# A change to a kernel

A Trainium2 kernel in raw Bass. Each change is traced through the code before it is run; then its result is given, and at the end why.

## The inputs

The reference program's inputs, by name, type and shape:

~~~text
x: float32 [32, 256, 256]
ctx_1024: float32 [32, 120, 256]
fside_BxSxS2_0: float32 [32, 256, 120]
mask_BxSxS2_ik1: int32 [32, 256, 120]
L0_attn_Wq: float32 [256, 1024]
L0_attn_Wk: float32 [256, 256]
L0_attn_Wv: float32 [256, 256]
L0_attn_Wo: float32 [1024, 256]
L0_attn_Wvg: float32 [256, 256]
L0_attn_bvg: float32 [256]
L0_attn_Wog: float32 [256, 1024]
L0_attn_bog: float32 [1024]
L0_attn_Wqi: float32 [256, 256]
L0_attn_Wki: float32 [256, 64]
L0_attn_Wwi: float32 [256, 4]
L0_attn_bi: float32 [4]
L0_xattn_wq_k: float32 [256, 256]
L0_xattn_wq_b: float32 [256]
L0_xattn_wk_k: float32 [256, 256]
L0_xattn_wk_b: float32 [256]
L0_xattn_wv_k: float32 [256, 256]
L0_xattn_wv_b: float32 [256]
L0_xattn_wo_k: float32 [256, 256]
L0_xattn_wo_b: float32 [256]
L0_ffn_gate_weight: float32 [8, 256]
L0_ffn_e_score_correction_bias: float32 [8]
L0_ffn_gate_proj: float32 [8, 128, 256]
L0_ffn_up_proj: float32 [8, 128, 256]
L0_ffn_down_proj: float32 [8, 256, 128]
~~~

## The kernel

This version passes the check below. Parts that the changes do not touch are left out, as marked.

~~~python
from contextlib import ExitStack
import numpy as np
import concourse.bass as bass
from concourse import mybir
F = mybir.dt.float32
R = mybir.dt.float32r
I32 = mybir.dt.int32
ALU = mybir.AluOpType
ACT = mybir.ActivationFunctionType
B, L, C = 32, 256, 256
P = 128
T = L // P
CT = C // P
H, G, D = 16, 4, 64
RG = H // G
HI = 4
KSEL = 64
SCALE = D ** -0.5
# ... lines 19 to 24 stand in the diff
ROT = RG * D + D
ST = RG * 2 * D + 3 * D
HT = H * D // P
O_IDX = 0
O_PJ = O_IDX + CT * NIDX
O_VG = O_PJ + CT * G * NPJ
O_OG = O_VG + CT * G * D
O_WO = O_OG + CT * H * D
N_W1 = O_WO + HT * C
K_BVG = 0
K_BI = K_BVG + G * D
K_BOG = K_BI + HI
N_K1 = K_BOG + HT
PRODUCTS = (("h", "h"), ("h", "l"), ("l", "h"))
class Fills:
# ... lines 40 to 42 left out
    def bank(self, name):
        return self.banks[self.at[name][0]]
    def wait_free(self, eng, name):
        b, n = self.at[name]
        if n:
            eng.wait_ge(self.free[b], n)
    def wait_full(self, eng, name):
        b, n = self.at[name]
        eng.wait_ge(self.full[b], n + 1)
    def wait_drained(self, eng, name):
        b, n = self.at[name]
        eng.wait_ge(self.free[b], n + 1)
    def filled(self, ins, name):
# ... lines 56 to 90 stand in the diff
            return ctx.enter_context(nc.sbuf_tensor("s_" + name, shape, dt))
        sems = []
        def sem(name):
            sems.append(keep.enter_context(nc.semaphore("s_" + name)))
            return sems[-1]
# ... lines 96 to 101 stand in the diff
        stats, mv = sb("stats", [P, T, 6]), sb("mv", [P, T, 2])
        var, rstd, nt = sb("var", [P, T]), sb("rstd", [P, T]), sb("nt", [P, T])
# ... lines 104 to 115 stand in the diff
        g1t = sb("g1t", [P, HT, L])
        t1, t2, rs = sb("t1", [P, T, ROT]), sb("t2", [P, T, ROT]), sb("rs", [P, T, ROT])
# ... lines 118 to 129 stand in the diff
        x1b = sb("x1b", [P, T, C])
        psb = [ctx.enter_context(nc.psum_tensor(f"s_ps{i}", [P, 512], F)) for i in range(8)]
        full, free = [sem(f"full{i}") for i in range(8)], [sem(f"free{i}") for i in range(8)]
        s_own = {e: sem("own_" + e) for e in ("dve", "pool")}
        arrive, fetched = sem("arrive"), sem("fetched")
        guess, rstd_ready, xn_ready = sem("guess"), sem("rstd_ready"), sem("xn_ready")
# ... lines 136 to 147 stand in the diff
        const_in, split = sem("const_in"), sem("split")
        stage_in = [sem("stage_in0"), sem("stage_in1")]
        xin_in, xres_in, stored = sem("xin_in"), sem("xres_in"), sem("stored")
        w_hi = sem("w_hi")
        first, last = in_iteration[0].num, in_iteration[-1].num
        assert last - first == len(in_iteration) - 1
        def fills(attend, prepare):
            b, a = [], []
# ... lines 156 to 162 stand in the diff
        def iterations(eng, body):
            def meet(n):
                eng.drain().then_inc(arrive, 1)
                eng.wait_ge(go, n)
                eng.sem_inc(passed, 1)
# ... lines 168 to 177 left out
        CH = 1024
        stage = [sm[:, :, :, :].rearrange("p a b c -> p (a b c)"),
                 pr[:, :, :, :].rearrange("p a b c -> p (a b c)")]
        chunks = [(o, min(CH, N_W1 - o)) for o in range(0, N_W1, CH)]
        block = ctx.enter_context(nc.Block())
        @block.sync
        def _(sp):
            sp.dma_start(xin[:, :, :], x[0].rearrange("(t p) c -> p t c", p=P)).then_inc(xin_in, 16)
            for n, (o, m) in enumerate(chunks):
                if n >= 2:
                    sp.wait_ge(split, n - 1)
                sp.dma_start(stage[n % 2][:, 0:m], w1[:, o:o + m]).then_inc(stage_in[n % 2], 16)
            sp.dma_start(cst[:, :], k1).then_inc(const_in, 16)
            sp.dma_start(cs[:, :, :, :], rope).then_inc(const_in, 16)
            sp.dma_start(idn[:, :], ident).then_inc(const_in, 16)
            def rows(t, b):
                return t[bass.ds(b, 1)].rearrange("o (t p) c -> p (o t) c", p=P)
            def body(b, attend, prepare, fetch):
                it = b + 1
                if attend:
                    sp.dma_start(xres[:, :, :], rows(x, b)).then_inc(xres_in, 16)
                if prepare and fetch:
                    sp.wait_ge(xn_ready, T)
                    sp.dma_start(xin[:, :, :], rows(x, b + 2)).then_inc(xin_in, 16)
                if attend:
# ... lines 203 to 209 stand in the diff
                    sp.sem_inc(fetched, 1)
                sp.wait_ge(arrive, 4)
                sp.sem_clear(range(first, last + 1))
                sp.sem_inc(go, 1)
            PRIME = 1
# ... lines 215 to 224 left out
        def _(pool):
            own = [0]
            def link(ins):
                own[0] += 1
                ins.then_inc(s_own["pool"], 1)
                pool.wait_ge(s_own["pool"], own[0])
            pool.wait_ge(const_in, 48)
            def body(b, attend, prepare, fetch):
                own[0] = 0
                fb, fa = fills(attend, prepare)
                for s in self_stages(attend, prepare):
                    kind, a = s[0], s[1:]
                    if kind == "a_norm":
                        pool.wait_ge(guess, 1)
                        for n in range(3):
                            link(nc.gpsimd.tensor_tensor(nt[:, :], rstd[:, :], rstd[:, :], ALU.mult))
                            link(nc.gpsimd.tensor_tensor(nt[:, :], nt[:, :], var[:, :], ALU.mult))
                            link(nc.gpsimd.tensor_scalar(nt[:, :], nt[:, :], -0.5, 1.5, ALU.mult, ALU.add))
                            i = nc.gpsimd.tensor_tensor(rstd[:, :], rstd[:, :], nt[:, :], ALU.mult)
                            if n < 2:
# ... lines 245 to 279 stand in the diff
            for n, (o, m) in enumerate(chunks):
# ... lines 281 to 286 stand in the diff
                    kind, a = s[0], s[1:]
                    if kind == "a_xt":
                        fa.wait_full(act, s)
                        if attend:
                            fb.wait_full(act, ("b_pj", 0, 1))
                            act.wait_ge(xct_ready, 2)
                        nc.scalar.activation(xnt["h"][:, :, :], fa.bank(s)[:, :].rearrange("p (c l) -> p c l", l=L),
                                             ACT.Copy).then_inc(xnt_hi, 1)
                    elif kind == "a_ix":
                        t, = a
                        fa.wait_full(act, s)
                        ps = fa.bank(s)
                        hs = ist[:, t, 0:HI * 2 * D].rearrange("p (h s d) -> p h s d", s=2, d=D)
                        ks = ist[:, t, HI * 2 * D:ST].rearrange("p (s d) -> p s d", d=D)
# ... lines 301 to 307 stand in the diff
                        fa.drained(nc.scalar.activation(iqt[:, 2 * j:2 * j + 2, :],
                                   fa.bank(s)[:, :].rearrange("p (h l) -> p h l", l=L), ACT.Copy), s)
                    elif kind == "a_ikx":
                        fa.wait_full(act, s)
                        fa.drained(nc.scalar.activation(ikt[:, :, :],
# ... lines 313 to 340 stand in the diff
                        fb.drained(nc.scalar.activation(kt[:, g % 2, :, :],
                                   fb.bank(s)[:, :].rearrange("p (h l) -> p h l", l=L), ACT.Copy), s)
                    elif kind == "b_qx":
                        g, j = a
                        fb.wait_full(act, s)
                        fb.drained(nc.scalar.activation(qt[:, g % 2, 2 * j:2 * j + 2, :],
                                   fb.bank(s)[:, :].rearrange("p (h l) -> p h l", l=L), ACT.Copy), s)
                    elif kind == "b_e":
                        u, = a
                        act.wait_ge(nm_ready, u + 1)
                        if u >= 2:
                            fb.wait_full(act, ("b_t", u - 2, 1))
                        for h in range(RG):
                            ins = nc.scalar.activation(pr[:, u % 2, h, :], sm[:, u % 2, h, :], ACT.Exp,
                                                       bias=nm[:, u % 2, h:h + 1], scale=SCALE,
                                                       accum_out=rsum[:, u % 2, h:h + 1])
                        ins.then_inc(exp_done, 1)
                    elif kind == "b_t":
                        u, j = a
# ... lines 360 to 366 stand in the diff
            own = [0]
            def link(ins):
                own[0] += 1
                ins.then_inc(s_own["dve"], 1)
                dve.wait_ge(s_own["dve"], own[0])
            for n, (o, m) in enumerate(chunks):
                dve.wait_ge(w_hi, n + 1)
# ... lines 374 to 379 stand in the diff
                fb, fa = fills(attend, prepare)
                for s in self_stages(attend, prepare):
                    kind, a = s[0], s[1:]
                    if kind == "a_norm":
# ... lines 384 to 392 left out
                        nc.vector.tensor_scalar(rstd[:, :].bitcast(I32), nt[:, :].bitcast(I32), -1.0, float(MAGIC),
                                                ALU.mult, ALU.add).then_inc(guess, 1)
                    elif kind == "a_xn":
                        dve.wait_ge(rstd_ready, 1)
                        for t in range(T):
                            nc.vector.tensor_scalar(xn[:, t, :], xin[:, t, :], mv[:, t, 0:1], rstd[:, t:t + 1],
                                                    ALU.subtract, ALU.mult).then_inc(xn_ready, 1)
                    elif kind == "a_xt":
                        dve.wait_ge(xnt_hi, 1)
                        fa.drained(nc.vector.tensor_tensor(xnt["l"][:, :, :],
                                   fa.bank(s)[:, :].rearrange("p (c l) -> p c l", l=L),
                                   xnt["h"][:, :, :].bitcast(F), ALU.subtract), s)
                    elif kind == "a_ix":
                        t, = a
                        dve.wait_ge(ist_hi, t + 1)
                        ps = fa.bank(s)
                        hs = ist[:, t, 0:HI * 2 * D].rearrange("p (h s d) -> p h s d", s=2, d=D)
                        ks = ist[:, t, HI * 2 * D:ST].rearrange("p (s d) -> p s d", d=D)
                        nc.vector.tensor_tensor(hs[:, :, 1, :], ps[:, 0:HI * D].rearrange("p (h d) -> p h d", d=D),
                                                hs[:, :, 0, :].bitcast(F), ALU.subtract)
                        fa.drained(nc.vector.tensor_tensor(ks[:, 1, :], ps[:, HI * D:HI * D + D],
# ... lines 414 to 423 stand in the diff
                                ins = nc.vector.scalar_tensor_tensor(score[:, t, :], sig[:, j, i, :], wt,
                                                                     score[:, t, :], ALU.mult, ALU.add)
                            if i == 0:
                                link(ins)
# ... lines 428 to 439 stand in the diff
                                                      cst[:, K_BVG:K_BVG + G * D].unsqueeze(1).broadcast_to([P, T, G * D]),
                                                      ALU.add)
                        fb.drained(ins, s)
                    elif kind == "b_pj":
# ... lines 444 to 446 left out
                        if g:
                            dve.wait_ge(summed, n - 1)
                        ps = fb.bank(s)
                        r5 = ps[:, 0:ROT].rearrange("p (h s d) -> p h s d", s=2, d=D // 2)
                        o5 = t2[:, t, :].rearrange("p (h s d) -> p h s d", s=2, d=D // 2)
                        nc.vector.tensor_tensor(t1[:, t, :].rearrange("p (h d) -> p h d", d=D),
                                                ps[:, 0:ROT].rearrange("p (h d) -> p h d", d=D),
                                                cs[:, t, 0, :].unsqueeze(1).broadcast_to([P, RG + 1, D]), ALU.mult)
                        nc.vector.tensor_tensor(o5, r5[:, :, ::-1, :],
                                                cs[:, t, 1, :].rearrange("p (s d) -> p s d", s=2).unsqueeze(1)
# ... lines 457 to 465 stand in the diff
                        fb.wait_full(dve, s)
                        if u >= 2 and j == 0:
                            dve.wait_ge(exp_done, u - 1)
                        for i in range(2):
                            h = 2 * j + i
                            ins = nc.vector.tensor_tensor_reduce(
                                out=sm[:, u % 2, h, :], in0=fb.bank(s)[:, i * L:(i + 1) * L], in1=mb[:, t, :],
                                scale=1.0, scalar=LOWEST, op0=ALU.add, op1=ALU.max, accum_out=mx[:, u % 2, h:h + 1])
                        fb.drained(ins, s)
                        if j == 1:
                            fb.wait_drained(dve, s)
                            nc.vector.tensor_scalar(nm[:, u % 2, :], mx[:, u % 2, :], -SCALE, None, ALU.mult)\
                                .then_inc(nm_ready, 1)
                    elif kind == "b_n":
# ... lines 480 to 511 stand in the diff
            pe.wait_ge(split, len(chunks))
# ... lines 513 to 524 stand in the diff
            def body(b, attend, prepare, fetch):
                fb, fa = fills(attend, prepare)
                for s in self_stages(attend, prepare):
                    kind, a = s[0], s[1:]
                    if kind == "a_xt":
                        pe.wait_ge(xn_ready, T)
                        fa.wait_free(pe, s)
# ... lines 532 to 536 left out
                    elif kind == "a_ix":
                        t, = a
                        fa.wait_drained(pe, ("a_xt",))
                        fa.wait_free(pe, s)
                        fa.filled(project(fa.bank(s)[:, 0:NIDX], lambda k, c: xnt[k][:, c, t * P:(t + 1) * P],
                                          weight(O_IDX, NIDX, 0, NIDX), CT), s)
                    elif kind == "a_iqx":
                        j, = a
                        for t in range(T):
                            fa.wait_drained(pe, ("a_ix", t))
                        fa.wait_free(pe, s)
# ... lines 548 to 554 left out
                    elif kind == "a_ikx":
                        fa.wait_free(pe, s)
# ... lines 557 to 561 left out
                    elif kind == "a_si":
                        t, j = a
                        fa.wait_drained(pe, ("a_ikx",))
                        fa.wait_drained(pe, ("a_iqx", j))
                        fa.wait_free(pe, s)
# ... lines 567 to 583 left out
                    elif kind == "b_pj":
                        g, t = a
                        src = xct if g else xnt
                        if g:
                            pe.wait_ge(xct_ready, 2)
# ... lines 589 to 591 left out
                    elif kind == "b_kx":
                        g, = a
                        pe.wait_ge(stacked, T * (g + 1))
# ... lines 595 to 600 left out
                    elif kind == "b_qx":
# ... lines 602 to 608 left out
                        fb.filled(ins, s)
                    elif kind == "b_s":
                        u, j = a
                        g, t = u // T, u % T
                        fb.wait_drained(pe, ("b_kx", g))
                        fb.wait_drained(pe, ("b_qx", g, j))
                        fb.wait_free(pe, s)
                        for i in range(2):
                            for k in range(2):
                                ins = mm(fb.bank(s)[:, i * L:(i + 1) * L], qt[:, g % 2, 2 * j + i, t * P:(t + 1) * P],
# ... lines 619 to 650 stand in the diff
HPT = P // DX
HC = 4
XSCALE = DX ** -0.5
NEG = 1.0e9
E, I = 8, 128
NGRP, TOPG, TOPK = 4, 2, 2
GSZ = E // NGRP
O_XQ = 0
O_XK = O_XQ + CT * C
O_XV = O_XK + CT * C
# ... lines 661 to 703 left out
def cross_and_feed(nc, keep, x1, ctxt, gp, mask, out, w2, k2, ident, batches=B):
    with ExitStack() as ctx:
        def sb(name, shape, dt=F):
            return ctx.enter_context(nc.sbuf_tensor("x_" + name, shape, dt))
        sems = []
        def sem(name):
            sems.append(keep.enter_context(nc.semaphore("x_" + name)))
            return sems[-1]
        wh, wl = sb("wh", [P, N_W2], R), sb("wl", [P, N_W2], R)
        w = {"h": wh, "l": wl}
        cst = sb("cst", [P, N_K2])
        idn = sb("idn", [P, P])
# ... lines 716 to 724 left out
        xnt = {k: sb("xnt" + k, [P, CT, L], R) for k in "hl"}
# ... lines 726 to 734 left out
        sm, rs = sb("sm", [P, T, HX]), sb("rs", [P, T, HX])
        ptc = sb("ptc", [P, HX, L])
        ox = {k: sb("ox" + k, [P, CT, L], R) for k in "hl"}
        xres, xb = sb("xres", [P, T, C]), sb("xb", [P, T, C])
# ... lines 739 to 752 left out
        full, free = [sem(f"full{i}") for i in range(8)], [sem(f"free{i}") for i in range(8)]
        s_own = {e: sem("own_" + e) for e in ("dve", "pool")}
        arrive, fetched = sem("arrive"), sem("fetched")
        guess, rstd_ready, xn_ready = sem("guess"), sem("rstd_ready"), sem("xn_ready")
        xin_read = sem("xin_read")
        ctt_hi, xnt_hi, ox_hi, x2t_hi = sem("ctt_hi"), sem("xnt_hi"), sem("ox_hi"), sem("x2t_hi")
        neg_ready, kf_ready, kbd_ready = sem("neg_ready"), sem("kf_ready"), sem("kbd_ready")
        qx_ready, nmx_ready, exp_done, pc_ready = sem("qx_ready"), sem("nmx_ready"), sem("exp_done"), sem("pc_ready")
        x2c_ready, sc_exp, cw_ready = sem("x2c_ready"), sem("sc_exp"), sem("cw_ready")
        sg_ready, hf_ready, hr_ready = sem("sg_ready"), sem("hf_ready"), sem("hr_ready")
        gp_here, xb_ready, last_add = sem("gp_here"), sem("xb_ready"), sem("last_add")
        xres_here = sem("xres_here")
        in_iteration = list(sems)
        go, passed = sem("go"), sem("passed")
        const_in, split, w_hi = sem("const_in"), sem("split"), sem("w_hi")
        stage_in = [sem("stage_in0"), sem("stage_in1")]
        xin_in, ctx_in, mi_in, gp_in, xres_in = (sem(n) for n in ("xin_in", "ctx_in", "mi_in", "gp_in", "xres_in"))
        stored, zeroed = sem("stored"), sem("zeroed")
        first, last = in_iteration[0].num, in_iteration[-1].num
        assert last - first == len(in_iteration) - 1
        def fills(feed, prepare):
            stages = cross_stages(feed, prepare)
            return (Fills(psb[0:4], full[0:4], free[0:4],
                          [s for s in stages if s[0] in ("f_gt", "f_gu", "f_cb", "f_dn")]),
                    Fills(psb[4:8], full[4:8], free[4:8],
                          [s for s in stages if s[0] in ("c_ct", "c_kv", "c_xt", "c_q", "c_l", "c_p", "c_o", "c_w", "c_x3")]))
# ... lines 779 to 793 left out
        CH = 1024
        stage = [ptc[:, :, :].rearrange("p a b -> p (a b)")[:, n * CH:(n + 1) * CH] for n in range(2)]
        chunks = [(o, min(CH, N_W2 - o)) for o in range(0, N_W2, CH)]
        block = ctx.enter_context(nc.Block())
        @block.sync
        def _(sp):
# ... lines 800 to 806 left out
            for n, (o, m) in enumerate(chunks):
                if n >= 2:
                    sp.wait_ge(split, n - 1)
                sp.dma_start(stage[n % 2][:, 0:m], w2[:, o:o + m]).then_inc(stage_in[n % 2], 16)
            sp.dma_start(cst[:, :], k2).then_inc(const_in, 16)
            sp.dma_start(idn[:, :], ident).then_inc(const_in, 16)
            def body(b, feed, prepare, fetch):
                ff, fc = fills(feed, prepare)
                if prepare:
                    sp.dma_start(gpt[:, :, :], rows(gp, b + 1)).then_inc(gp_in, 16)
                    sp.dma_start(xres[:, :, :], rows(x1, b + 1)).then_inc(xres_in, 16)
# ... lines 818 to 851 left out
        def _(pool):
            own = [0]
            def link(ins):
                own[0] += 1
                ins.then_inc(s_own["pool"], 1)
                pool.wait_ge(s_own["pool"], own[0])
# ... lines 858 to 912 left out
        def _(act):
# ... lines 914 to 922 left out
            def body(b, feed, prepare, fetch):
                ff, fc = fills(feed, prepare)
                for s in cross_stages(feed, prepare):
# ... lines 926 to 930 left out
                    elif kind == "c_q":
                        fc.wait_full(act, s)
                        for c in range(CT):
                            ins = nc.scalar.activation(qf[:, c, :], fc.bank(s)[:, c * L:(c + 1) * L], ACT.Identity,
                                                       bias=qb4[:, c:c + 1], scale=XSCALE)
                        fc.drained(ins, s)
                    elif kind == "c_e":
                        t, = a
                        act.wait_ge(nmx_ready, t + 1)
                        for h in range(HX):
                            ins = nc.scalar.activation(lm[:, t, h, :], lm[:, t, h, :], ACT.Exp,
                                                       bias=nmx[:, t, h:h + 1], accum_out=sm[:, t, h:h + 1])
# ... lines 943 to 966 left out
        def _(dve):
            own = [0]
            def link(ins):
                own[0] += 1
                ins.then_inc(s_own["dve"], 1)
                dve.wait_ge(s_own["dve"], own[0])
# ... lines 973 to 1024 left out
            def body(b, feed, prepare, fetch):
                own[0] = 0
                ff, fc = fills(feed, prepare)
                for s in cross_stages(feed, prepare):
# ... lines 1029 to 1040 left out
                    elif kind == "c_kv":
                        fc.wait_full(dve, s)
                        ps = fc.bank(s)
# ... lines 1044 to 1047 left out
                        for c in range(CT):
                            o = CT * LC + c * P
                            to = vpad[0:LC, c, :, :].rearrange("p j n -> p (j n)")
# ... lines 1051 to 1055 left out
                    elif kind == "c_l":
# ... lines 1057 to 1060 left out
                        for j in range(HC):
                            h = i * HC + j
                            ins = nc.vector.tensor_tensor_reduce(
                                out=lm[:, t, h, :], in0=fc.bank(s)[:, j * LC:(j + 1) * LC], in1=neg[:, t, :],
                                scale=1.0, scalar=LOWEST, op0=ALU.add, op1=ALU.max, accum_out=mx[:, t, h:h + 1])
# ... lines 1066 to 1097 left out
                    elif kind == "f_rt":
# ... lines 1099 to 1103 left out
                        pairs = sfc[:, :, :].rearrange("p t (g k) -> p t g k", k=GSZ)
# ... lines 1105 to 1147 left out
        def _(pe):
# ... lines 1149 to 1151 left out
            def project(out, lhs, rhs, tiles):
                n, last = 0, len(PRODUCTS) * tiles - 1
                for c in range(tiles):
                    for a, b in PRODUCTS:
                        ins = nc.tensor.matmul(out, lhs(a, c), rhs(b, c), start=(n == 0), stop=(n == last))
                        n += 1
                return ins
            def weight(o, width, at, n):
                return lambda k, c: w[k][:, o + c * width + at:o + c * width + at + n]
# ... lines 1161 to 1279 left out
    half = np.arange(0, D, 2, dtype=np.float32) / np.float32(D)
# ... lines 1281 to 1287 left out
    own = (np.arange(P)[:, None] // DX == np.arange(HPT)[None, :]).astype(np.float32)
# ... lines 1289 to 1305 left out
~~~

## The check

Each version is built for the chip and then run in the instruction-level simulator with its race detector on. The run must end, and the outputs must be finite and agree with the reference within bounds. A version can fail by a data race, a semaphore race, a deadlock, NaN or inf, wrong values, a read of memory that it has not written, or a refusal by the build. The simulator fills memory that was never written with NaN and refuses most reads of bytes that still belong to an earlier tile.

## Change 1, to the kernel above

~~~diff
--- before.py
+++ after.py
@@ -19,6 +19,7 @@
 EPS = 1e-5
 MASKED = -1e30
 LOWEST = -3.0e38
+TAKEN = -64.0
 MAGIC = 0x5F3759DF
 NIDX = HI * D + D + HI
 NPJ = RG * D + 2 * D
@@ -56,35 +57,54 @@
         ins.then_inc(self.full[self.at[name][0]], 1)
     def drained(self, ins, name):
         ins.then_inc(self.free[self.at[name][0]], 1)
+NTK = KSEL // 8
+NTA = 5
+AHEAD = 2
 def self_stages(attend, prepare):
-    ahead = []
+    units = G * T
+    ahead = [[], [], [], [], [], [], [], [], []]
     if prepare:
-        ahead = [[("a_norm",), ("a_xn",)], [("a_xt",)], [("a_ix", 0), ("a_ix", 1)],
-                 [("a_iqx", 0), ("a_iqx", 1), ("a_ikx",), ("a_si", 0, 0), ("a_si", 0, 1)],
-                 [("a_si", 1, 0), ("a_si", 1, 1)] + [("a_tk", 0, r) for r in range(0, 3)],
-                 [("a_tk", 0, r) for r in range(3, 8)],
-                 [("a_tk", 1, r) for r in range(0, 4)], [("a_tk", 1, r) for r in range(4, 8)]]
+        ahead = [[("a_norm",), ("a_xn",), ("a_xt",)], [("a_ix", 0), ("a_ix", 1)],
+                 [("a_iqx", 0), ("a_iqx", 1), ("a_ikx",)], [("a_si", 0, 0), ("a_si", 0, 1)],
+                 [("a_si", 1, 0), ("a_si", 1, 1)], [("a_tk", 0)], [("a_tk", 1)], [("a_tk", 2)],
+                 [("a_tk", r) for r in range(3, NTA)]]
     if not attend:
         return [s for slot in ahead for s in slot]
-    out = [("b_mk",), ("b_cp",), ("b_vg",)] + [("b_og", j) for j in range(HT // 2)]
-    out += [("b_pj", 0, 0), ("b_pj", 0, 1)]
-    if ahead:
-        out += ahead[0]
-    out += [("b_kx", 0), ("b_qx", 0, 0), ("b_qx", 0, 1), ("b_s", 0, 0), ("b_s", 0, 1), ("b_e", 0)]
-    for u in range(G * T):
-        g = u // T
-        if u % T == 0 and g + 1 < G:
-            out += [("b_pj", g + 1, 0), ("b_pj", g + 1, 1)]
-        if u % T == 1 and g + 1 < G:
-            out += [("b_kx", g + 1), ("b_qx", g + 1, 0), ("b_qx", g + 1, 1)]
-        if u + 1 < G * T:
-            out += [("b_s", u + 1, 0), ("b_s", u + 1, 1), ("b_e", u + 1)]
-        out += [("b_n", u), ("b_t", u, 0), ("b_t", u, 1)]
+    def logits(u):
+        return [("b_s", u, 0), ("b_s", u, 1), ("b_e", u)]
+    def stacks(g):
+        return [("b_kx", g), ("b_qx", g, 0), ("b_qx", g, 1)]
+    out = [("b_vg",), ("b_cp",), ("b_pj", 0, 0), ("b_pj", 0, 1), ("b_og", 0)]
+    out += [("b_tk", NTA), ("b_og", 1)] + ahead[0][:2] + [("b_tk", NTA + 1)]
+    out += [("b_og", 2), ("b_og", 3), ("b_tk", NTA + 2), ("b_mk",)] + ahead[0][2:]
+    out += stacks(0) + logits(0) + [("b_pj", 1, 0), ("b_pj", 1, 1)] + logits(1)
+    for u in range(units + 1):
+        if u < units:
+            out += [("b_n", u)]
+        if u >= 2:
+            out += [("b_g", u - 2)]
+        if u < units:
+            out += [("b_t", u, 0), ("b_t", u, 1)]
+        if u == 0:
+            out += stacks(1)
+        if u + AHEAD < units:
+            out += logits(u + AHEAD)
+        if u < units:
+            out += [("b_l", u, 0), ("b_l", u, 1)]
+        if u >= 2:
+            out += [("b_h", u - 2)]
+        if u == units:
+            out += [("b_w1a",)]
         if u >= 1:
             out += [("b_o", u - 1)]
-        if ahead and u + 1 < len(ahead):
+        if u + 1 < len(ahead):
             out += ahead[u + 1]
-    return out + [("b_o", G * T - 1), ("b_wo",)]
+        g = u // T + 2
+        if u % T == 0 and g < G:
+            out += [("b_pj", g, 0), ("b_pj", g, 1)]
+        if u % T == 1 and g < G:
+            out += stacks(g)
+    return out + [("b_w0",), ("b_g", units - 1), ("b_h", units - 1), ("b_w1b",)]
 def self_attention(nc, keep, x, x1, w1, k1, rope, ident, batches=B):
     with ExitStack() as ctx:
         def sb(name, shape, dt=F):
@@ -96,6 +116,7 @@
         wh, wl = sb("wh", [P, N_W1], R), sb("wl", [P, N_W1], R)
         w = {"h": wh, "l": wl}
         cst = sb("cst", [P, N_K1])
+        half = sb("half", [P, N_K1])
         cs = sb("cs", [P, T, 2, D])
         idn = sb("idn", [P, P])
         xin = sb("xin", [P, T, C])
@@ -104,12 +125,12 @@
         xn = sb("xn", [P, T, C])
         xnt = {k: sb("xnt" + k, [P, CT, L], R) for k in "hl"}
         ist = sb("ist", [P, T, ST], R)
-        wraw, wsig = sb("wraw", [P, T, HI]), sb("wsig", [P, T, HI])
+        wth, wt1 = sb("wth", [P, T, HI]), sb("wt1", [P, T, HI])
         iqt = sb("iqt", [P, HI, L], R)
         ikt = sb("ikt", [P, 2, L], R)
         sig = sb("sig", [P, 2, 2, L])
         score = sb("score", [P, T, L])
-        top8 = sb("top8", [P, 8])
+        top8 = sb("top8", [P, T, 8])
         xct = {k: sb("xct" + k, [P, CT, L], R) for k in "hl"}
         mb = sb("mb", [P, T, L])
         vg = sb("vg", [P, T, G * D])
@@ -118,12 +139,13 @@
         st = sb("st", [P, T, ST], R)
         kt = sb("kt", [P, 2, 2, L], R)
         qt = sb("qt", [P, 2, RG, L], R)
-        va = sb("va", [P, T, G, 2, D])
+        vf = sb("vf", [P, T, D])
+        va = {k: sb("va" + k, [P, T, G, 2, D], R) for k in "hl"}
         sm = sb("sm", [P, 2, RG, L])
         mx, nm = sb("mx", [P, 2, RG]), sb("nm", [P, 2, RG])
         pr = sb("pr", [P, 2, RG, L])
         rsum, rinv = sb("rsum", [P, 2, RG]), sb("rinv", [P, 2, RG])
-        pt = sb("pt", [P, 2, T, RG * P])
+        pt = {k: sb("pt" + k, [P, 2, T, RG * P], R) for k in "hl"}
         on = sb("on", [P, 2, 2, P])
         ot = {k: sb("ot" + k, [P, HT, L], R) for k in "hl"}
         xres = sb("xres", [P, T, C])
@@ -136,12 +158,13 @@
         xnt_hi = sem("xnt_hi")
         ist_hi = sem("ist_hi")
         sig_ready, sig_used = sem("sig_ready"), sem("sig_used")
+        wt_ready = sem("wt_ready")
         xct_ready, vg_ready = sem("xct_ready"), sem("vg_ready")
-        turned, summed, stacked = sem("turned"), sem("summed"), sem("stacked")
-        va_ready = sem("va_ready")
+        turned, summed, rounded, stacked = sem("turned"), sem("summed"), sem("rounded"), sem("stacked")
+        va_hi, va_ready = sem("va_hi"), sem("va_ready")
         nm_ready, exp_done = sem("nm_ready"), sem("exp_done")
-        rinv_ready, pr_ready = sem("rinv_ready"), sem("pr_ready")
-        on_ready, ot_ready = sem("on_ready"), sem("ot_ready")
+        rinv_ready, pr_ready, pt_hi = sem("rinv_ready"), sem("pr_ready"), sem("pt_hi")
+        on_ready, ot_hi, ot_ready = sem("on_ready"), sem("ot_hi"), sem("ot_ready")
         last_add = sem("last_add")
         in_iteration = list(sems)
         go, passed = sem("go"), sem("passed")
@@ -156,7 +179,8 @@
             for s in self_stages(attend, prepare):
                 if s[0] in ("a_xt", "a_ix", "a_iqx", "a_ikx", "a_si"):
                     a.append(s)
-                elif s[0] in ("b_vg", "b_og", "b_pj", "b_kx", "b_qx", "b_s", "b_t", "b_o", "b_wo"):
+                elif s[0] in ("b_vg", "b_og", "b_pj", "b_kx", "b_qx", "b_s", "b_t", "b_o", "b_w0",
+                              "b_w1a"):
                     b.append(s)
             return (Fills(psb[0:5], full[0:5], free[0:5], b),
                     Fills(psb[5:8], full[5:8], free[5:8], a))
@@ -203,7 +227,8 @@
                     sp.wait_ge(xres_in, (b + 1) * 16)
                     sp.wait_ge(stored, (b + PRIME) * 16)
                     sp.sem_inc(last_add, 1)
-                    fills(attend, prepare)[0].wait_drained(sp, ("b_wo",))
+                    for s in (("b_w0",), ("b_w1a",)):
+                        fills(attend, prepare)[0].wait_drained(sp, s)
                     sp.dma_start(rows(x1, b), x1b[:, :, :]).then_inc(stored, 16)
                 if prepare and fetch:
                     sp.wait_ge(xin_in, (b + 3) * 16)
@@ -245,35 +270,41 @@
                                 link(i)
                             else:
                                 i.then_inc(rstd_ready, 1)
-                    elif kind == "b_cp":
-                        for k in "hl":
-                            nc.gpsimd.tensor_copy(xct[k][:, :, :], xnt[k][:, :, :].bitcast(F))\
-                                .then_inc(xct_ready, 1)
+                    elif kind == "a_ix":
+                        t, = a
+                        pool.wait_ge(ist_hi, t + 1)
+                        nc.gpsimd.tensor_scalar(wt1[:, t, :], wth[:, t, :], 1.0, None, ALU.add).then_inc(wt_ready, 1)
                     elif kind == "b_pj":
                         g, t = a
                         n = g * T + t
                         pool.wait_ge(turned, n + 1)
+                        if g:
+                            pool.wait_ge(stacked, n - 1)
                         nc.gpsimd.tensor_tensor(rs[:, t, :], t1[:, t, :], t2[:, t, :], ALU.add).then_inc(summed, 1)
-                        pool.wait_ge(summed, n + 1)
-                        if g:
-                            fb.wait_full(pool, ("b_qx", g - 1, RG // 2 - 1))
                         q = rs[:, t, 0:RG * D].rearrange("p (h d) -> p h d", d=D)
                         qs = st[:, t, 0:RG * 2 * D].rearrange("p (h s d) -> p h s d", s=2, d=D)
                         k, ks = rs[:, t, RG * D:ROT], st[:, t, RG * 2 * D:ST].rearrange("p (s d) -> p s d", d=D)
-                        nc.gpsimd.tensor_copy(qs[:, :, 0, :], q)
-                        link(nc.gpsimd.tensor_copy(ks[:, 0:3:2, :], k.unsqueeze(1).broadcast_to([P, 2, D])))
+                        pool.wait_ge(rounded, n + 1)
                         nc.gpsimd.tensor_tensor(qs[:, :, 1, :], q, qs[:, :, 0, :].bitcast(F), ALU.subtract)
                         nc.gpsimd.tensor_tensor(ks[:, 1, :], k, ks[:, 0, :].bitcast(F), ALU.subtract)\
                             .then_inc(stacked, 1)
-                    elif kind == "b_o":
+                        pool.wait_ge(va_hi, n + 1)
+                        nc.gpsimd.tensor_tensor(va["l"][:, t, g, :, :], vf[:, t, :].unsqueeze(1).broadcast_to([P, 2, D]),
+                                                va["h"][:, t, g, :, :].bitcast(F), ALU.subtract).then_inc(va_ready, 1)
+                    elif kind == "b_n":
+                        u, = a
+                        pool.wait_ge(rinv_ready, u + 1)
+                        for j in range(2):
+                            two = pr[:, u % 2, 2 * j:2 * j + 2, :]
+                            nc.gpsimd.tensor_tensor(two, two, rinv[:, u % 2, 2 * j:2 * j + 2].unsqueeze(2)
+                                                    .broadcast_to([P, 2, L]), ALU.mult).then_inc(pr_ready, 1)
+                    elif kind == "b_h":
                         u, = a
                         g, t = u // T, u % T
-                        pool.wait_ge(on_ready, u + 1)
-                        fb.wait_drained(pool, s)
-                        o = on[:, u % 2, :, :]
+                        pool.wait_ge(ot_hi, u + 1)
                         to = [ot[k][:, 2 * g:2 * g + 2, t * P:(t + 1) * P] for k in "hl"]
-                        link(nc.gpsimd.tensor_copy(to[0], o))
-                        nc.gpsimd.tensor_tensor(to[1], o, to[0].bitcast(F), ALU.subtract).then_inc(ot_ready, 1)
+                        nc.gpsimd.tensor_tensor(to[1], on[:, u % 2, :, :], to[0].bitcast(F), ALU.subtract)\
+                            .then_inc(ot_ready, 1)
             iterations(pool, body)
         @block.scalar
         def _(act):
@@ -281,6 +312,7 @@
                 act.wait_ge(stage_in[n % 2], 16 * (n // 2 + 1))
                 nc.scalar.activation(wh[:, o:o + m], stage[n % 2][:, 0:m], ACT.Copy).then_inc(w_hi, 1)
             act.wait_ge(const_in, 48)
+            act.wait_ge(split, len(chunks) + 1)
             def body(b, attend, prepare, fetch):
                 fb, fa = fills(attend, prepare)
                 for s in self_stages(attend, prepare):
@@ -301,7 +333,7 @@
                         nc.scalar.activation(hs[:, :, 0, :], ps[:, 0:HI * D].rearrange("p (h d) -> p h d", d=D), ACT.Copy)
                         nc.scalar.activation(ks[:, 0:3:2, :], ps[:, HI * D:HI * D + D].unsqueeze(1).broadcast_to([P, 2, D]),
                                              ACT.Copy)
-                        nc.scalar.activation(wraw[:, t, :], ps[:, HI * D + D:NIDX], ACT.Copy).then_inc(ist_hi, 1)
+                        nc.scalar.activation(wth[:, t, :], ps[:, HI * D + D:NIDX], ACT.Tanh, scale=0.5).then_inc(ist_hi, 1)
                     elif kind == "a_iqx":
                         j, = a
                         fa.wait_full(act, s)
@@ -313,28 +345,43 @@
                                    fa.bank(s)[:, :].rearrange("p (h l) -> p h l", l=L), ACT.Copy), s)
                     elif kind == "a_si":
                         t, j = a
-                        if j == 0:
-                            act.wait_ge(ist_hi, t + 1)
-                            nc.scalar.activation(wsig[:, t, :], wraw[:, t, :], ACT.Sigmoid)
                         fa.wait_full(act, s)
                         if t:
                             act.wait_ge(sig_used, j + 1)
                         for i in range(2):
                             h = 2 * j + i
-                            ins = nc.scalar.activation(sig[:, j, i, :], fa.bank(s)[:, i * L:(i + 1) * L], ACT.Sigmoid,
-                                                       bias=cst[:, K_BI + h:K_BI + h + 1])
+                            ins = nc.scalar.activation(sig[:, j, i, :], fa.bank(s)[:, i * L:(i + 1) * L], ACT.Tanh,
+                                                       bias=half[:, K_BI + h:K_BI + h + 1], scale=0.5)
                         fa.drained(ins, s)
                     elif kind == "b_vg":
                         fb.wait_drained(act, s)
-                        nc.scalar.activation(vg[:, :, :], vg[:, :, :], ACT.Sigmoid).then_inc(vg_ready, 1)
+                        nc.scalar.activation(vg[:, :, :], vg[:, :, :], ACT.Tanh, scale=0.5).then_inc(vg_ready, 1)
+                    elif kind == "b_cp":
+                        nc.scalar.activation(xct["h"][:, :, :], xnt["h"][:, :, :].bitcast(F), ACT.Copy)\
+                            .then_inc(xct_ready, 1)
                     elif kind == "b_og":
                         j, = a
                         fb.wait_full(act, s)
                         for i in range(2):
                             m = 2 * j + i
-                            ins = nc.scalar.activation(g1t[:, m, :], fb.bank(s)[:, i * L:(i + 1) * L], ACT.Sigmoid,
-                                                       bias=cst[:, K_BOG + m:K_BOG + m + 1])
+                            ins = nc.scalar.activation(g1t[:, m, :], fb.bank(s)[:, i * L:(i + 1) * L], ACT.Tanh,
+                                                       bias=half[:, K_BOG + m:K_BOG + m + 1], scale=0.5)
                         fb.drained(ins, s)
+                    elif kind == "b_pj":
+                        g, t = a
+                        n = g * T + t
+                        act.wait_ge(summed, n + 1)
+                        if g:
+                            fb.wait_full(act, ("b_qx", g - 1, RG // 2 - 1))
+                        q = rs[:, t, 0:RG * D].rearrange("p (h d) -> p h d", d=D)
+                        qs = st[:, t, 0:RG * 2 * D].rearrange("p (h s d) -> p h s d", s=2, d=D)
+                        k, ks = rs[:, t, RG * D:ROT], st[:, t, RG * 2 * D:ST].rearrange("p (s d) -> p s d", d=D)
+                        nc.scalar.activation(qs[:, :, 0, :], q, ACT.Copy)
+                        nc.scalar.activation(ks[:, 0:3:2, :], k.unsqueeze(1).broadcast_to([P, 2, D]), ACT.Copy)\
+                            .then_inc(rounded, 1)
+                        fb.wait_drained(act, s)
+                        nc.scalar.activation(va["h"][:, t, g, :, :], vf[:, t, :].unsqueeze(1).broadcast_to([P, 2, D]),
+                                             ACT.Copy).then_inc(va_hi, 1)
                     elif kind == "b_kx":
                         g, = a
                         fb.wait_full(act, s)
@@ -360,7 +407,16 @@
                         fb.wait_full(act, s)
                         if u >= 2:
                             fb.wait_full(act, ("b_o", u - 2))
-                        fb.drained(nc.scalar.activation(pt[:, u % 2, j, :], fb.bank(s)[:, :], ACT.Copy), s)
+                        nc.scalar.activation(pt["h"][:, u % 2, :, j * 2 * P:(j + 1) * 2 * P],
+                                             fb.bank(s)[:, :].rearrange("p (k n) -> p k n", k=T), ACT.Copy)\
+                            .then_inc(pt_hi, 1)
+                    elif kind == "b_h":
+                        u, = a
+                        g, t = u // T, u % T
+                        act.wait_ge(on_ready, u + 1)
+                        fb.wait_drained(act, ("b_o", u))
+                        nc.scalar.activation(ot["h"][:, 2 * g:2 * g + 2, t * P:(t + 1) * P], on[:, u % 2, :, :], ACT.Copy)\
+                            .then_inc(ot_hi, 1)
             iterations(act, body)
         @block.vector
         def _(dve):
@@ -374,6 +430,7 @@
                 nc.vector.tensor_tensor(wl[:, o:o + m], stage[n % 2][:, 0:m], wh[:, o:o + m].bitcast(F),
                                         ALU.subtract).then_inc(split, 1)
             dve.wait_ge(const_in, 48)
+            nc.vector.tensor_scalar(half[:, :], cst[:, :], 0.5, None, ALU.mult).then_inc(split, 1)
             dve.wait_ge(xin_in, 16)
             def body(b, attend, prepare, fetch):
                 own[0] = 0
@@ -414,10 +471,12 @@
                                                            ks[:, 0, :].bitcast(F), ALU.subtract), s)
                     elif kind == "a_si":
                         t, j = a
+                        if j == 0:
+                            dve.wait_ge(wt_ready, t + 1)
                         fa.wait_drained(dve, s)
                         for i in range(2):
                             h = 2 * j + i
-                            wt = wsig[:, t, h:h + 1]
+                            wt = wt1[:, t, h:h + 1]
                             if h == 0:
                                 ins = nc.vector.tensor_scalar(score[:, t, :], sig[:, j, i, :], wt, None, ALU.mult)
                             else:
@@ -428,12 +487,20 @@
                             else:
                                 ins.then_inc(sig_used, 1)
                                 dve.wait_ge(sig_used, 2 * t + j + 1)
-                    elif kind == "a_tk":
-                        t, r = a
-                        link(nc.vector.max(top8[:, :], score[:, t, :]))
-                        link(nc.vector.match_replace(score[:, t, :], top8[:, :], score[:, t, :], -1.0))
+                    elif kind in ("a_tk", "b_tk"):
+                        for t in range(T):
+                            nc.vector.max(top8[:, t, :], score[:, t, :]).then_inc(s_own["dve"], 1)
+                        for t in range(T):
+                            own[0] += 1
+                            dve.wait_ge(s_own["dve"], own[0])
+                            nc.vector.match_replace(score[:, t, :], top8[:, t, :], score[:, t, :], TAKEN)\
+                                .then_inc(s_own["dve"], 1)
+                        own[0] += T
+                        dve.wait_ge(s_own["dve"], own[0])
+                    elif kind == "b_cp":
+                        nc.vector.tensor_copy(xct["l"][:, :, :], xnt["l"][:, :, :].bitcast(F)).then_inc(xct_ready, 1)
                     elif kind == "b_mk":
-                        link(nc.vector.tensor_scalar(mb[:, :, :], score[:, :, :], 0.0, MASKED, ALU.is_ge, ALU.mult))
+                        link(nc.vector.tensor_scalar(mb[:, :, :], score[:, :, :], TAKEN / 2, MASKED, ALU.is_ge, ALU.mult))
                     elif kind == "b_vg":
                         fb.wait_full(dve, s)
                         ins = nc.vector.tensor_tensor(vg[:, :, :], fb.bank(s)[:, :].rearrange("p (t n) -> p t n", t=T),
@@ -457,9 +524,10 @@
                                                 .broadcast_to([P, RG + 1, 2, D // 2]), ALU.mult).then_inc(turned, 1)
                         if n == 0:
                             dve.wait_ge(vg_ready, 1)
-                        fb.drained(nc.vector.tensor_tensor(
-                            va[:, t, g, :, :], ps[:, ROT:NPJ].unsqueeze(1).broadcast_to([P, 2, D]),
-                            vg[:, t, g * D:(g + 1) * D].unsqueeze(1).broadcast_to([P, 2, D]), ALU.mult), s)
+                        if g:
+                            dve.wait_ge(va_ready, n - 1)
+                        fb.drained(nc.vector.scalar_tensor_tensor(vf[:, t, :], vg[:, t, g * D:(g + 1) * D], 1.0,
+                                                                  ps[:, ROT:NPJ], ALU.add, ALU.mult), s)
                     elif kind == "b_s":
                         u, j = a
                         t = u % T
@@ -480,32 +548,38 @@
                         u, = a
                         dve.wait_ge(exp_done, u + 1)
                         nc.vector.reciprocal(rinv[:, u % 2, :], rsum[:, u % 2, :]).then_inc(rinv_ready, 1)
-                        dve.wait_ge(rinv_ready, u + 1)
-                        for h in range(RG):
-                            ins = nc.vector.tensor_scalar(pr[:, u % 2, h, :], pr[:, u % 2, h, :],
-                                                          rinv[:, u % 2, h:h + 1], None, ALU.mult)
-                        ins.then_inc(pr_ready, 1)
-                    elif kind == "b_o":
+                    elif kind == "b_l":
+                        u, j = a
+                        dve.wait_ge(pt_hi, 2 * u + j + 1)
+                        to = [pt[k][:, u % 2, :, j * 2 * P:(j + 1) * 2 * P] for k in "hl"]
+                        fb.drained(nc.vector.tensor_tensor(
+                            to[1], fb.bank(("b_t", u, j))[:, :].rearrange("p (k n) -> p k n", k=T), to[0].bitcast(F),
+                            ALU.subtract), ("b_t", u, j))
+                    elif kind == "b_g":
                         u, = a
                         g, t = u // T, u % T
                         if u == 0:
                             for j in range(HT // 2):
                                 fb.wait_drained(dve, ("b_og", j))
-                        fb.wait_full(dve, s)
+                        fb.wait_full(dve, ("b_o", u))
                         if u >= 2:
                             dve.wait_ge(ot_ready, u - 1)
-                        o = fb.bank(s)[:, :].rearrange("p (i v q) -> p i v q", v=2, q=P)
+                        o = fb.bank(("b_o", u))[:, :].rearrange("p (i v q) -> p i v q", v=2, q=P)
                         for v, part in enumerate((slice(0, D), slice(D, P))):
-                            ins = nc.vector.tensor_tensor(on[part, u % 2, :, :], o[part, :, v, :],
-                                                          g1t[part, 2 * g:2 * g + 2, t * P:(t + 1) * P], ALU.mult)
+                            ins = nc.vector.scalar_tensor_tensor(
+                                on[part, u % 2, :, :], g1t[part, 2 * g:2 * g + 2, t * P:(t + 1) * P], 1.0,
+                                o[part, :, v, :], ALU.add, ALU.mult)
                             if v == 0:
                                 ins.then_inc(on_ready, 1)
-                        fb.drained(ins, s)
-                    elif kind == "b_wo":
+                        fb.drained(ins, ("b_o", u))
+                    elif kind in ("b_w0", "b_w1b"):
+                        t = int(kind == "b_w1b")
+                        s = ("b_w1a",) if t else s
                         fb.wait_full(dve, s)
-                        dve.wait_ge(last_add, 1)
-                        fb.drained(nc.vector.tensor_tensor(x1b[:, :, :], fb.bank(s)[:, :].rearrange("p (t n) -> p t n", t=T),
-                                                           xres[:, :, :], ALU.add), s)
+                        if t == 0:
+                            dve.wait_ge(last_add, 1)
+                        fb.drained(nc.vector.scalar_tensor_tensor(x1b[:, t, :], fb.bank(s)[:, 0:C], 0.25, xres[:, t, :],
+                                                                  ALU.mult, ALU.add), s)
             iterations(dve, body)
         @block.tensor
         def _(pe):
@@ -513,12 +587,10 @@
             pe.wait_ge(const_in, 48)
             def mm(out, lhs, rhs, start, stop):
                 return nc.tensor.matmul(out, lhs, rhs, start=start, stop=stop)
-            def project(out, lhs, rhs, tiles):
-                n, last = 0, len(PRODUCTS) * tiles - 1
-                for c in range(tiles):
-                    for a, b in PRODUCTS:
-                        ins = mm(out, lhs(a, c), rhs(b, c), n == 0, n == last)
-                        n += 1
+            def project(out, lhs, rhs, tiles, start=True, stop=True):
+                pairs = [(c, a, b) for c in (range(tiles) if isinstance(tiles, int) else tiles) for a, b in PRODUCTS]
+                for n, (c, a, b) in enumerate(pairs):
+                    ins = mm(out, lhs(a, c), rhs(b, c), start and n == 0, stop and n == len(pairs) - 1)
                 return ins
             def weight(o, width, at, n):
                 return lambda k, c: w[k][:, o + c * width + at:o + c * width + at + n]
@@ -619,32 +691,37 @@
                                          kt[:, g % 2, k, :], k == 0, k == 1)
                         fb.filled(ins, s)
                     elif kind == "b_t":
-                        u, k = a
-                        pe.wait_ge(pr_ready, u + 1)
+                        u, j = a
+                        pe.wait_ge(pr_ready, 2 * u + j + 1)
                         fb.wait_free(pe, s)
-                        for h in range(RG):
-                            ins = nc.tensor.transpose(fb.bank(s)[:, h * P:(h + 1) * P],
-                                                      pr[:, u % 2, h, k * P:(k + 1) * P], idn[:, :])
+                        for k in range(T):
+                            for i in range(2):
+                                o = k * 2 * P + i * P
+                                ins = nc.tensor.transpose(fb.bank(s)[:, o:o + P],
+                                                          pr[:, u % 2, 2 * j + i, k * P:(k + 1) * P], idn[:, :])
                         fb.filled(ins, s)
                     elif kind == "b_o":
                         u, = a
                         g = u // T
                         for j in range(2):
                             fb.wait_drained(pe, ("b_t", u, j))
-                        for t in range(T):
-                            fb.wait_drained(pe, ("b_pj", g, t))
+                        pe.wait_ge(va_ready, T * (g + 1))
                         fb.wait_free(pe, s)
-                        for k in range(T):
-                            ins = mm(fb.bank(s)[:, :], va[:, k, g, :, :].rearrange("p a d -> p (a d)"),
-                                     pt[:, u % 2, k, :], k == 0, k == T - 1)
-                        fb.filled(ins, s)
-                    elif kind == "b_wo":
+                        fb.filled(project(fb.bank(s)[:, :], lambda m, k: va[m][:, k, g, :, :].rearrange("p a d -> p (a d)"),
+                                          lambda m, k: pt[m][:, u % 2, k, :], T), s)
+                    elif kind == "b_w0":
+                        pe.wait_ge(ot_ready, G * T - 1)
+                        fb.wait_free(pe, s)
+                        fb.filled(project(fb.bank(s)[:, 0:C], lambda k, c: ot[k][:, c, 0:P], weight(O_WO, C, 0, C), HT), s)
+                    elif kind == "b_w1a":
+                        pe.wait_ge(ot_ready, G * T - T)
+                        fb.wait_free(pe, s)
+                        project(fb.bank(s)[:, 0:C], lambda k, c: ot[k][:, c, P:2 * P], weight(O_WO, C, 0, C),
+                                range(0, HT - 2), stop=False)
+                    elif kind == "b_w1b":
                         pe.wait_ge(ot_ready, G * T)
-                        fb.wait_free(pe, s)
-                        for t in range(T):
-                            ins = project(fb.bank(s)[:, t * L:(t + 1) * L], lambda k, c: ot[k][:, c, t * P:(t + 1) * P],
-                                          weight(O_WO, C, 0, C), HT)
-                        fb.filled(ins, s)
+                        fb.filled(project(fb.bank(("b_w1a",))[:, 0:C], lambda k, c: ot[k][:, c, P:2 * P],
+                                          weight(O_WO, C, 0, C), range(HT - 2, HT), start=False), ("b_w1a",))
             iterations(pe, body)
 LC = 120
 HX, DX = 16, 16
~~~

### Trace

1. The hunks in diff order.
- Constants and stages: adds TAKEN, NTA=5 and AHEAD=2, and rewrites `self_stages` (new `b_tk`, `b_g`, `b_l`, `b_h`, `b_w0`, `b_w1a`, `b_w1b`).
- Buffers: adds `half`, `wth`, `wt1` and `vf`; splits `va` and `pt` into h/l; `top8` gains T.
- Semaphores: adds `wt_ready`, `rounded`, `va_hi`, `pt_hi`, `ot_hi`. The fill list gets `b_w0` and `b_w1a` and keeps banks 0-4.
- SP: waits for two drains before the store.
- Pool: does `wt1`, the low parts, the `pr` scaling and the low part of `ot`.
- ACT: Tanh instead of Sigmoid, high parts; `b_t` no longer drains its bank.
- DVE: `half`, top-8 over both t, `vf`, `b_l`, `b_g`, and a final add in two halves.
- PE: three-product `b_o`, `b_t` by head pairs, split output projection.

2. Space. N_W1 = 6280 + 8*256 = 8328, so `wh` and `wl` take 66,624 bytes per partition. The new `pt` pair takes 16,384, the `va` pair 8,192, `half` 1,072 and `vf` 512. Adding every listed buffer gives about 202,700 bytes. The Trainium skill's SBUF page gives about 208 KiB usable, or 212,992, so roughly 10 KB remain.

3. Values. `wt1` = tanh(x/2)+1 = 2σ, and `sig` = 2σ-1. The row score is therefore 4Σσσ minus a constant of the query row, so its order holds. Scores lie in about [-8, 8]; TAKEN/2 = -32 separates taken entries. Value and output gates each carry a factor 2, and 0.25 in `b_w0`/`b_w1b` removes the 4. Rounds: `a_tk` 0..4 plus `b_tk` 5, 6, 7 make 8 = NTK. This part agrees.

4. `half` is written after `const_in` 48. ACT waits `split >= len(chunks)+1`, which includes that increment, before any bias read. Closed by `act.wait_ge(split, len(chunks) + 1)`.

5. Own semaphore in `a_tk`: two `max` raise it by 2, then waits at own+1 and own+2, two `match_replace` raise it by 2 more, and `own[0] += T` brings the count to +4. All increments are on VectorE, whose queue is strict FIFO by the skill's PSUM page, so each wait names one increment.

6. Could `a_xt` overwrite `xnt` while `b_og` still reads it, now that `b_og` follows `b_pj`? ACT's `a_xt` waits `fa.wait_full(act, s)`. PE fills `a_xt` after `b_og` 3 in stage order, and the Trainium skill says that matmuls complete in program order. The `b_vg` and `b_og` matmuls themselves are left out, but that order covers them.

7. `b_pj` chain for n=2 (g=1, t=0). DVE waits summed >= 1 and va_ready >= 1, so `t1`, `t2` and `vf` of n=0 are free. Pool waits stacked >= 1 before `rs`. ACT waits for `b_qx` 0,1 full before writing `st`; Pool's `st` low writes follow `rounded >= 3`. For n=7 the waits are 6, 6 and 6. At n=0 `vg_ready` comes from `b_vg`, an earlier ACT stage. No cycle here, and buffer reuse is ordered.

8. Bank counts for the b fills. The changed drain is the place to test: `b_t` formerly ended in `fb.drained(... , s)` on ACT; now ACT only does `.then_inc(pt_hi, 1)`, and `fb.drained(..., ("b_t", u, j))` sits in DVE's `b_l`. The stages up to `b_l` of u=0 give this fill list:
- 0 vg, 1 pj00, 2 pj01, 3 og0, 4 og1, 5 og2, 6 og3
- 7 kx0, 8 qx00, 9 qx01, 10 s00, 11 s01
- 12 pj10, 13 pj11, 14 s10, 15 s11
- 16 t00, 17 t01, 18 kx1, 19 qx10, 20 qx11, 21 s20, 22 s21.
The last seven come from `b_t`, then `if u == 0: out += stacks(1)`, then `logits(u + AHEAD)`. Only afterwards come `("b_l", u, 0), ("b_l", u, 1)`.

9. Which bank does s20 take? The body of the mapping in `Fills` (lines 40 to 42) is left out. The printed methods use a fixed (bank, n) pair per name with a wait on free >= n, the form of a rotation over the banks in list order. With five banks, fill 16 (t00) is bank 1, n=3, and fill 21 (s20) is bank 1, n=4. PE's `fb.wait_free(pe, s)` for s20 thus needs free[1] >= 4. Drains of pj00, og3 and s01 supply 3; the fourth is the drain of t00.

10. Who drains t00, and can it run? It is DVE's `b_l` (0,0). DVE walks the same stage list and meets `b_s` (2,0) first, where it executes `fb.wait_full(dve, s)`. That wait needs PE to fill s20. PE waits for free[1] = 4, DVE waits for full of s20, and the only remaining increment of free[1] is behind DVE's wait. ACT cannot help: its `b_t` raises only `pt_hi`, and its `b_e` 2 waits on `nm_ready` from DVE.

11. Do later trips have the same distance? At u=1 the fills are t10, t11, s30, s31 and then `b_l`: four fills, no reuse before the drain. At u=3 `stacks(3)` comes after `b_l`. Only u=0 puts three stack fills in between, so the distance is exactly five there. The cycle is in the first attending iteration and depends on no timing.

12. Remaining places. `b_o` waits both `b_t` drains and va_ready = T(g+1). `b_g` u reads the bank that `b_o` u filled one trip earlier. `b_h` reads `on` after its second half by `wait_drained(act, ("b_o", u))`, and Pool follows `ot_hi`. `b_w1a` opens a group in its own bank, and `b_w1b` continues it with start=False; `b_w0` is in another bank. `b_w1a` needs ot_ready >= 6, and `b_h` 5 precedes it at u=7. These hold.

13. Weighing. Data hazards, values and space close. The cycle of PE at `b_s` (2,0) on free[1] and DVE at `b_s` (2,0) before `b_l` (0,0) holds on every schedule, given the rotation that the left-out lines most likely define. The forecast is a hang at u=0 of the first attending batch.

Verdict before the run: it deadlocks (chance of passing: 8 in 100).

### Result

The version deadlocked.

~~~text
DeadlockException: Deadlock detected!
simulate(): machine quiescent with 15 timeline(s) still parked — deadlock:
  Core 0: PE waits for ACT, ACT waits for DVE, DVE waits for PE.
  The program has branches, so an instruction said to be still to come may never run.
  Core 0: PE is stuck at I-2502 (Matmult, kernel.py:589): s_free1 (Sem109) is 3 and must be >= 4. ACT I-639 (Activation, kernel.py:367) adds 1 on each pass of its loop, and ACT is stuck in that loop at I-683; 41 more instructions would add to it.
  Core 0: ACT is stuck at I-683 (EventSemaphore, just before kernel.py:401): s_nm_ready (Sem136) is 2 and must be >= 3. DVE I-1457 (TensorScalarPtr, kernel.py:545) adds 1 on each pass of its loop, and DVE is stuck in that loop at I-1481; 23 more instructions would add to it.
  Core 0: DVE is stuck at I-1481 (EventSemaphore, just before kernel.py:539): s_full1 (Sem101) is 4 and must be >= 5. P
~~~

## Trying a fix

Steps 8 to 11 found this fault. PE at `s_free1` 3, needing 4, is `b_s` (2,0) waiting for bank 1, last filled by `b_t` (0,0); DVE at `s_full1` 4, needing 5, stands before `b_l` (0,0); ACT at `s_nm_ready` 2, needing 3, is `b_e` 2.

~~~diff
--- before.py
+++ after.py
@@ -88,8 +88,8 @@
         if u == 0:
             out += stacks(1)
+        if u < units:
+            out += [("b_l", u, 0), ("b_l", u, 1)]
         if u + AHEAD < units:
             out += logits(u + AHEAD)
-        if u < units:
-            out += [("b_l", u, 0), ("b_l", u, 1)]
         if u >= 2:
             out += [("b_h", u - 2)]
~~~

`b_l` has work on DVE only, so the swap leaves the fill list and banks alone. DVE now drains `b_t` (0,0) and (0,1) before it waits for `b_s` (2,0). `b_l` needs only `pt_hi` from the earlier `b_t` stages, so it closes no new cycle. The other fills come at least five places after a fill whose drain stage stands earlier. No space is added. A race or value fault behind the hang is the remaining risk. Chance of passing: 85 in 100.

The patched version passed the check.

The run confirms that draining `b_t` before the later logits removes the hang, and that the values and remaining waits pass the check; the patched version was not run on a chip. The patch cures the fault and adds no wait. It gives up DVE's chance to take `b_s` of unit u + 2 ahead of `b_l` u. The swap acts for u = 0 to 5, though only u = 0 had the cycle. In the printed stage order no other fill stands in such a cycle, again given the rotation over the banks that the left-out lines of `Fills` define.

## Why change 1 failed

The rule is from the code: each engine runs its stages in list order, and a bank is refilled only once `free` has counted its earlier drains. The release of a bank must therefore stand in the list before any wait, on the releasing engine, for the refill or for work that comes only after the refill.

Before the change ACT drained the bank within `b_t`, the stage that fills it, so no other fill stood between the two. A chip (not run) would hang too: the waits are real and the cycle depends on no timing.

The trace in hindsight. Steps 8 to 11 decided it and hold: the fill list, the shared bank, the drain placed in `b_l`, and the distance of five at u = 0 alone. Step 9 rested on the left-out lines of `Fills` for the rotation; the failing run agrees with it for bank 1. Step 6 leaned on left-out `b_vg` and `b_og` matmuls. The first run had passed the stages of step 6 when it hung, and its printed message reports no race there; it ended before the values of step 3 could be compared. The patched version ran to the end and passed with both in it, though no run tested either alone.

To carry over. When the release of a rotating bank moves to a later stage, on the same engine or another, count the fills between that bank's fill and its new release. If the count reaches the number of banks, look whether the releasing engine first waits for the refill, or for work that another engine does only after it.
